# A change to a kernel

A Trainium2 kernel in raw Bass. Each change is traced through the code before it is run; then its result is given, and at the end why.

## The inputs

The reference program's inputs, by name, type and shape:

~~~text
x: float32 [8, 1024, 128]
adj: float32 [1024, 1024]
L0_gnn_W1: float32 [256, 128]
L0_gnn_b1: float32 [256]
L0_gnn_g1: float32 [256]
L0_gnn_be1: float32 [256]
L0_gnn_W2: float32 [128, 256]
L0_gnn_b2: float32 [128]
L0_gnn_g2: float32 [128]
L0_gnn_be2: float32 [128]
L1_gnn_W: float32 [128, 128]
L1_gnn_b_lin: float32 [128]
L1_gnn_b: float32 [128]
L2_gnn_W1: float32 [128, 128]
L2_gnn_b1: float32 [128]
L2_gnn_W2: float32 [128, 128]
L2_gnn_b2: float32 [128]
L3_gnn_W: float32 [128, 128]
L3_gnn_a: float32 [256, 1]
~~~

## The kernel

This version passes the check below. Parts that the changes do not touch are left out, as marked.

~~~python
from contextlib import ExitStack, contextmanager
import concourse.bass as bass
from concourse import mybir
ALU = mybir.AluOpType
ACT = mybir.ActivationFunctionType
F32 = mybir.dt.float32
BF16 = mybir.dt.bfloat16
AX_X = mybir.AxisListType.X
P = 128
N = 1024
NT = N // P
RETIRED = []
@contextmanager
def semaphore(nc, name):
# ... lines 15 to 21 left out
def load_adjacency(nc, S, adj, tag="0"):
    with semaphore(nc, "adj_loaded" + tag) as adj_loaded, nc.Block() as block:
        @block.sync
        def _(sp):
            for h in range(4):
                sp.dma_start(S["adj"][:, 2 * h:2 * h + 2, :],
                             adj.rearrange("(t p) n -> p t n", p=P)[:, 2 * h:2 * h + 2, :]).then_inc(adj_loaded, 16)
            sp.wait_ge(adj_loaded, 64)
def build_constants(nc, S):
    with semaphore(nc, "filled") as filled, semaphore(nc, "selected") as selected, nc.Block() as block:
        @block.gpsimd
        def _(pool):
            nc.gpsimd.memset(S["ident"][:, :], 0.0).then_inc(filled, 1)
            nc.gpsimd.memset(S["ones"][:, :], 1.0).then_inc(filled, 1)
            pool.wait_ge(filled, 2)
            nc.gpsimd.affine_select(out=S["ident"][:, :], in_=S["ident"][:, :], compare_op=ALU.not_equal, fill=1.0,
                                    base=0, pattern=[[-1, P]], channel_multiplier=1).then_inc(selected, 1)
            pool.wait_ge(selected, 1)
            nc.gpsimd.tensor_copy(S["ident16"][:, :], S["ident"][:, :]).then_inc(filled, 1)
            pool.wait_ge(filled, 3)
def clear_reflectors(nc, S):
    with semaphore(nc, "v_cleared") as v_cleared, nc.Block() as block:
        @block.vector
        def _(dve):
            nc.vector.memset(S["V"][:, :, :], 0.0).then_inc(v_cleared, 1)
            dve.wait_ge(v_cleared, 1)
def build_laplacian(nc, S, gcn=False):
    A, L, ident = S["adj"], S["L"], S["ident"]
    with ExitStack() as ctx:
        tag = "g" if gcn else "l"
        sem = lambda n: ctx.enter_context(semaphore(nc, tag + n))
        turned = [ctx.enter_context(nc.psum_tensor(f"{tag}lap_turned{k}", [P, 2, 512], F32)) for k in range(2)]
        drow = ctx.enter_context(nc.psum_tensor(tag + "lap_drow", [P, 2, 512], F32))
        st = ctx.enter_context(nc.sbuf_tensor(tag + "lap_stat", [P, 12, NT], F32))
        junk = ctx.enter_context(nc.sbuf_tensor(tag + "lap_junk", [P, N], F32))
        dg = ctx.enter_context(nc.sbuf_tensor(tag + "lap_diag", [P, NT, P], F32))
        rows, cols, diag, deg, root, rinv, tmp, half, pos, dd = (st[:, i, :] for i in range(10))
        tr_done, tr_copied, summed, deg_ready, root_ready, dg_ready, row_ready = map(
            sem, ("lap_tr_done", "lap_tr_copied", "lap_summed", "lap_deg_ready", "lap_root_ready", "lap_dg_ready", "lap_row_ready"))
        chain = sem("lap_chain")
        block = ctx.enter_context(nc.Block())
        @block.tensor
        def _(pe):
            for t in range(NT):
                if t >= 2:
                    pe.wait_ge(tr_copied, t - 1)
                for s in range(NT):
                    last = nc.tensor.transpose(turned[t % 2][:, s // 4, (s % 4) * P:(s % 4) * P + P],
                                               A[:, s, t * P:(t + 1) * P], ident[:, :])
                last.then_inc(tr_done, 1)
            pe.wait_ge(dg_ready, NT)
            for t in range(NT):
                last = nc.tensor.matmul(drow[:, t // 4, (t % 4) * P:(t % 4) * P + P], S["ones"][:, :], dg[:, t, :],
                                        start=True, stop=True)
            last.then_inc(row_ready, 1)
        @block.scalar
        def _(act):
            for t in range(NT):
                act.wait_ge(tr_done, t + 1)
                nc.scalar.activation(L[:, t, :], turned[t % 2][:, :, :].rearrange("p a c -> p (a c)"), ACT.Copy).then_inc(tr_copied, 1)
            act.wait_ge(deg_ready, 1)
            nc.scalar.activation(root, deg, ACT.Sqrt).then_inc(root_ready, 1)
# ... lines 84 to 86 left out
            def link(ins):
                n[0] += 1
                ins.then_inc(chain, 1)
                dve.wait_ge(chain, n[0])
# ... lines 91 to 131 left out
def tridiagonalise(nc, S):
    A, V, ident, ones = S["L"], S["V"], S["ident"], S["ones"]
    dB, eB, hinv = S["dB"], S["eB"], S["hinv"]
    with ExitStack() as ctx:
        sem = lambda n: ctx.enter_context(semaphore(nc, "tri_" + n))
        sb = lambda n, s, d=F32: ctx.enter_context(nc.sbuf_tensor("tri_" + n, s, d))
        ps = lambda n, s: ctx.enter_context(nc.psum_tensor("tri_" + n, s, F32))
# ... lines 139 to 164 left out
        block = ctx.enter_context(nc.Block())
# ... lines 166 to 212 left out
        def _(pe):
# ... lines 214 to 218 left out
            for k, (b, it0, cnt, s0, s1) in enumerate(bodies):
                T = NT - b
                with pe.Fori(0, cnt) as it:
# ... lines 222 to 224 left out
                    for s in range(s0, s1):
                        r = s - s0
                        hot = Hw[:, s, 0:1].broadcast_to([P, 32])
                        def product(t):
                            for g in range(4):
                                cols = A[:, b + t, b * P:N].rearrange("p (c m) -> p c m", m=P)[:, :, 32 * g:32 * g + 32]
# ... lines 231 to 322 left out
        def _(dve):
            V_ = nc.vector
# ... lines 325 to 335 left out
            for k, (b, it0, cnt, s0, s1) in enumerate(bodies):
                T = NT - b
                act_t = slice(b, NT)
                with dve.Fori(0, cnt) as it:
# ... lines 340 to 349 left out
                    for s in range(s0, s1):
# ... lines 351 to 359 left out
                        V_.tensor_tensor_reduce(out=x2[:, act_t], in0=X, in1=X, scale=1.0, scalar=0.0, op0=ALU.mult, op1=ALU.add,
                                                accum_out=part[:, 0:1]).then_inc(norm_part, 1)
                        dve.wait_ge(pivot_ready, r + 1)
                        k_sg = mark(V_.tensor_scalar(sg[:, :], pivot(s)[:, 1:2], 0.0, -0.5, ALU.is_ge, ALU.add))
                        def turn():
                            dve.wait_ge(mv_ready, r + 1)
                            return mark(V_.transpose(tr[:, 0:T * 32], y[:, 0:T * 32]))
                        dve.wait_ge(root_ready, r + 1)
                        kk = mark(V_.reciprocal(rt[:, :], mu[:, :]))
                        ins = V_.tensor_scalar(f1, pivot(s)[:, 1:2], pivot(s)[:, 1:2], sigma, ALU.mult, ALU.is_lt)
# ... lines 370 to 403 left out
                        V_.scalar_tensor_tensor(out=x3[:, act_t], in0=tm, scalar=c4, in1=gx[:, act_t], op0=ALU.mult, op1=ALU.mult,
                                                accum_out=kp[:, 0:1]).then_inc(kappa_part, 1)
# ... lines 406 to 469 left out
NB = 8
D = 128
GR = NB * NT
def flat(ap):
    return ap.rearrange("p a c -> p (a c)")
def norm_relu(nc, S, tag):
    x, h = S["x"], S["h"]
    with ExitStack() as ctx:
        sem = lambda n: ctx.enter_context(semaphore(nc, f"ln{tag}_" + n))
        sb = lambda n, s: ctx.enter_context(nc.sbuf_tensor(f"ln{tag}_" + n, s, F32))
        tot = sb("tot", [P, GR]); mean = sb("mean", [P, GR]); ss = sb("ss", [P, GR]); var = sb("var", [P, GR])
        root = sb("root", [P, GR]); inv = sb("inv", [P, GR]); sq = sb("sq", [P, 2, NT, D])
        chain, centred, squared, summed, var_ready, root_ready = map(
            sem, ("chain", "centred", "squared", "summed", "var_ready", "root_ready"))
        block = ctx.enter_context(nc.Block())
        bc = lambda a, k=D: a.unsqueeze(2).broadcast_to([P, a.shape[1], k])
        @block.scalar
        def _(act):
            for b in range(NB):
                act.wait_ge(centred, b + 1)
                if b >= 2:
                    act.wait_ge(summed, b - 1)
                nc.scalar.activation(sq[:, b % 2, :, :], h[:, b * NT:(b + 1) * NT, :], ACT.Square).then_inc(squared, 1)
            act.wait_ge(var_ready, 1)
            nc.scalar.activation(root[:, :], var[:, :], ACT.Sqrt).then_inc(root_ready, 1)
# ... lines 495 to 498 left out
            def link(ins):
                n[0] += 1
                ins.then_inc(chain, 1)
                dve.wait_ge(chain, n[0])
# ... lines 503 to 525 left out
def load_rows(nc, S, x):
    with semaphore(nc, "x_loaded") as x_loaded, nc.Block() as block:
        @block.sync
        def _(sp):
            for b in range(NB):
                sp.dma_start(S["x"][:, b * NT:(b + 1) * NT, :], x[b].rearrange("(t p) d -> p t d", p=P)).then_inc(x_loaded, 16)
            sp.wait_ge(x_loaded, 16 * NB)
def store_rows(nc, S, out):
    with semaphore(nc, "out_stored") as out_stored, nc.Block() as block:
        @block.sync
        def _(sp):
            for b in range(NB):
                sp.dma_start(out[b].rearrange("(t p) d -> p t d", p=P), S["x"][:, b * NT:(b + 1) * NT, :]).then_inc(out_stored, 16)
            sp.wait_ge(out_stored, 16 * NB)
def gcn_layer(nc, S, prm):
    x, h, aT = S["x"], S["h"], S["aT"]
    F2, CH, NC = 2, 512, 2 * NB
    with ExitStack() as ctx:
        sem = lambda n: ctx.enter_context(semaphore(nc, "gcn_" + n))
        sb = lambda n, s: ctx.enter_context(nc.sbuf_tensor("gcn_" + n, s, F32))
        w1 = sb("w1", [P, F2, D]); w1T = sb("w1T", [D, F2, P]); w2 = sb("w2", [P, F2 * P]); w2T = sb("w2T", [P, F2, D])
        vec = sb("vec", [P, 3, F2]); vec2 = sb("vec2", [P, 3, 1])
        hb = sb("hb", [P, NT, D]); ag = sb("ag", [P, 2, CH]); z = sb("z", [P, F2, NB * N])
        st = sb("st", [P, F2, NC, 6]); mv = sb("mv", [P, F2, 2]); var = sb("var", [P, F2]); root = sb("root", [P, F2])
# ... lines 550 to 557 left out
        block = ctx.enter_context(nc.Block())
        @block.sync
        def _(sp):
            sp.dma_start(w1[:, :, :], prm["L0_gnn_W1"].rearrange("(f p) d -> p f d", p=P)).then_inc(loaded, 16)
            sp.dma_start(w2[:, :], prm["L0_gnn_W2"]).then_inc(loaded, 16)
            for i, k in enumerate(("b1", "g1", "be1")):
                for f in range(F2):
                    sp.dma_start(vec[:, i, f:f + 1], prm["L0_gnn_" + k][f * P:(f + 1) * P].rearrange("(p o) -> p o", o=1)).then_inc(loaded, 16)
            for i, k in enumerate(("b2", "g2", "be2")):
                sp.dma_start(vec2[:, i, :], prm["L0_gnn_" + k].rearrange("(p o) -> p o", o=1)).then_inc(loaded, 16)
        @block.gpsimd
        def _(pool):
            pool.sem_inc(agg_done, 2)
            with pool.Fori(0, NB) as b:
                pool.wait_ge(agg_done, 2 * b + 2)
                nc.gpsimd.tensor_copy(hb[:, :, :], h[:, bass.ds(b * NT, NT), :]).then_inc(hb_ready, 1)
        @block.tensor
        def _(pe):
            pe.wait_ge(loaded, 176)
            for f in range(F2):
                nc.tensor.transpose(psT[0][:, f, :], w1[:, f, :], S["ident"][:, :]).then_inc(w_turned, 1)
                nc.tensor.transpose(psT[0][:, 2 + f, :], w2[:, f * P:(f + 1) * P], S["ident"][:, :]).then_inc(w_turned, 1)
            pe.wait_ge(w_ready, 2)
            with pe.Fori(0, NB) as b:
                pe.wait_ge(hb_ready, b + 1)
                for c in range(2):
                    pe.wait_ge(agg_copied, 2 * b + (c + 1))
                    for t in range(NT):
                        last = nc.tensor.matmul(psA[c][:, :], hb[:, t, :], aT[:, t, c * CH:(c + 1) * CH], start=(t == 0), stop=(t == NT - 1))
# ... lines 587 to 592 left out
            for i in range(NC):
# ... lines 594 to 598 left out
                last.then_inc(o_done, 1)
            for i in range(NC):
# ... lines 601 to 603 left out
                for s in range(4):
                    last = nc.tensor.transpose(psT[i % 2][:, s, :], z[:, 0, i * CH + s * P:i * CH + (s + 1) * P], S["ident"][:, :])
                last.then_inc(t_done, 1)
        def evac(act, i):
            act.wait_ge(o_done, i + 1)
            nc.scalar.activation(z[:, 0, i * CH:(i + 1) * CH], psZ[i % 4][:, :], ACT.Identity, bias=vec2[:, 0, 0:1]).then_inc(o_copied, 1)
        @block.scalar
        def _(act):
            act.sem_inc(agg_copied, 2)
            act.sem_inc(z_copied, 4)
            act.sem_inc(z_done, 4)
            with act.Fori(0, NB) as b:
                for c in range(2):
                    act.wait_ge(agg_done, 2 * b + (c + 3))
                    act.wait_ge(z_done, 4 * b + (2 * c + 2))
                    nc.scalar.activation(ag[:, c, :], psA[c][:, :], ACT.Copy).then_inc(agg_copied, 1)
                for c in range(2):
                    for f in range(F2):
                        act.wait_ge(z_done, 4 * b + (2 * c + f + 5))
                        nc.scalar.activation(z[:, f, bass.ds(b * N + c * CH, CH)], psZ[2 * c + f][:, :], ACT.Identity,
                                             bias=vec[:, 0, f:f + 1]).then_inc(z_copied, 1)
# ... lines 625 to 627 left out
            for i in range(NC):
                for f in range(F2):
                    zc = z[:, f, i * CH:(i + 1) * CH]
                    nc.scalar.activation(zc, zc, ACT.Relu, bias=bi[:, f:f + 1], scale=sc[:, f:f + 1]).then_inc(relu_done, 1)
# ... lines 632 to 637 left out
            for i in range(NC):
                zc = z[:, 0, i * CH:(i + 1) * CH]
                nc.scalar.activation(zc, zc, ACT.Identity, bias=bi[:, 0:1], scale=sc[:, 0:1]).then_inc(y_done, 1)
        @block.vector
        def _(dve):
            V = nc.vector
            n = [0]
            def link(ins):
                n[0] += 1
                ins.then_inc(chain, 1)
                dve.wait_ge(chain, n[0])
            def affine(F, gamma, beta, k):
                V.tensor_scalar(var[:, 0:F], mv[:, 0:F, 1], EPS, None, ALU.add).then_inc(var_ready, 1)
                dve.wait_ge(root_ready, k + 1)
                link(V.reciprocal(inv[:, 0:F], root[:, 0:F]))
                link(V.tensor_tensor(inv[:, 0:F], inv[:, 0:F], var[:, 0:F], ALU.mult))
                link(V.tensor_tensor(inv[:, 0:F], inv[:, 0:F], root[:, 0:F], ALU.add))
                link(V.tensor_scalar(inv[:, 0:F], inv[:, 0:F], 0.5, None, ALU.mult))
                link(V.reciprocal(inv[:, 0:F], inv[:, 0:F]))
                V.tensor_tensor(sc[:, 0:F], inv[:, 0:F], gamma, ALU.mult).then_inc(aff_ready, 1)
                dve.wait_ge(aff_ready, 2 * k + 1)
                link(V.tensor_tensor(inv[:, 0:F], mv[:, 0:F, 0], sc[:, 0:F], ALU.mult))
                V.tensor_tensor(bi[:, 0:F], beta, inv[:, 0:F], ALU.subtract).then_inc(aff_ready, 1)
                dve.wait_ge(aff_ready, 2 * k + 2)
            dve.wait_ge(w_turned, 4)
            V.tensor_copy(w1T[:, :, :], psT[0][:, 0:2, :]).then_inc(w_ready, 1)
            V.tensor_copy(w2T[:, :, :], psT[0][:, 2:4, :]).then_inc(w_ready, 1)
            with dve.Fori(0, NB) as b:
                for c in range(2):
                    for f in range(F2):
                        dve.wait_ge(z_copied, 4 * b + (2 * c + f + 5))
                        V.bn_stats(st[:, f, bass.ds(b * 2 + c, 1), :].rearrange("p o s -> p (o s)"), z[:, f, bass.ds(b * N + c * CH, CH)]).then_inc(z_stat, 1)
            dve.wait_ge(z_stat, 4 * NB)
            for f in range(F2):
                link(V.bn_aggr(mv[:, f, :], st[:, f, :, :].rearrange("p c s -> p (c s)")))
            dve.wait_ge(loaded, 176)
            affine(F2, vec[:, 1, :], vec[:, 2, :], 0)
            for i in range(NC):
                dve.wait_ge(o_copied, i + 1)
                V.bn_stats(st[:, 0, i, :], z[:, 0, i * CH:(i + 1) * CH]).then_inc(z_stat, 1)
            dve.wait_ge(z_stat, 4 * NB + NC)
            link(V.bn_aggr(mv[:, 0, :], st[:, 0, :, :].rearrange("p c s -> p (c s)")))
            affine(1, vec2[:, 1, :], vec2[:, 2, :], 1)
            for i in range(NC):
                dve.wait_ge(t_done, i + 1)
                V.tensor_tensor(x[:, 4 * i:4 * i + 4, :], x[:, 4 * i:4 * i + 4, :], psT[i % 2][:, :, :], ALU.add).then_inc(t_added, 1)
            dve.wait_ge(t_added, NC)
def attention_layer(nc, S, prm, dot):
# ... lines 686 to 707 stand in the diff
            if dot:
                sp.dma_start(wt[:, :], prm["L1_gnn_W"]).then_inc(loaded, 16)
                sp.dma_start(cols[:, 0:1], prm["L1_gnn_b_lin"].rearrange("(p o) -> p o", o=1)).then_inc(loaded, 16)
                sp.dma_start(rows[:, 0, :], row(prm["L1_gnn_b_lin"])).then_inc(loaded, 16)
                sp.dma_start(rows[:, 1, :], row(prm["L1_gnn_b"])).then_inc(loaded, 16)
            else:
# ... lines 714 to 815 stand in the diff
            dve.wait_ge(loaded, 64)
            if dot:
                V.tensor_tensor(x[:, :, :], x[:, :, :], rows[:, 1, :].unsqueeze(1).broadcast_to([P, GR, D]), ALU.add).then_inc(chain, 1)
            else:
# ... lines 820 to 876 stand in the diff
        sem = lambda n: ctx.enter_context(semaphore(nc, "spec_" + n))
        sb = lambda n, s: ctx.enter_context(nc.sbuf_tensor("spec_" + n, s, F32))
        ps = lambda n, s: ctx.enter_context(nc.psum_tensor("spec_" + n, s, F32))
        w1 = sb("w1", [P, D]); w2 = sb("w2", [P, D]); b1 = sb("b1", [P, 1]); b2 = sb("b2", [P, D])
        hb = sb("hb", [P, NT, D]); ag = sb("ag", [P, 2, 512]); zz = sb("zz", [P, 2, 512])
        psA = [ps(f"psA{k}", [P, 512]) for k in range(2)]; psZ = [ps(f"psZ{k}", [P, 512]) for k in range(2)]
        psO = [ps(f"psO{k}", [P, 4, D]) for k in range(2)]; psY = [ps(f"psY{k}", [P, 4, D]) for k in range(2)]
        names = ("loaded", "hb_ready", "a_done", "a_copied", "z_done", "z_copied", "o_done", "o_copied", "y_done", "y_added")
        loaded, hb_ready, a_done, a_copied, z_done, z_copied, o_done, o_copied, y_done, y_added = (sem(k) for k in names)
        block = ctx.enter_context(nc.Block())
        @block.sync
        def _(sp):
            sp.dma_start(w1[:, :], prm["L2_gnn_W1"]).then_inc(loaded, 16)
            sp.dma_start(w2[:, :], prm["L2_gnn_W2"]).then_inc(loaded, 16)
            sp.dma_start(b1[:, :], prm["L2_gnn_b1"].rearrange("(p o) -> p o", o=1)).then_inc(loaded, 16)
            sp.dma_start(b2[:, :], prm["L2_gnn_b2"].rearrange("(o d) -> o d", o=1).broadcast_to([P, D])).then_inc(loaded, 16)
        @block.gpsimd
        def _(pool):
            pool.sem_inc(a_done, 2)
            with pool.Fori(0, NB) as b:
                pool.wait_ge(a_done, b * 2 + 2)
                nc.gpsimd.tensor_copy(hb[:, :, :], h[:, bass.ds(b * NT, NT), :]).then_inc(hb_ready, 1)
        @block.tensor
        def _(pe):
            pe.wait_ge(loaded, 64)
            with pe.Fori(0, NB) as b:
                pe.wait_ge(hb_ready, b + 1)
                for c in range(2):
                    for t in range(NT):
                        last = nc.tensor.matmul(psA[c][:, :], hb[:, t, :], U[:, t, c * 512:(c + 1) * 512], start=(t == 0), stop=(t == NT - 1))
                    last.then_inc(a_done, 1)
                for c in range(2):
                    pe.wait_ge(a_copied, b * 2 + (c + 1))
                    nc.tensor.matmul(psZ[c][:, :], w1[:, :], ag[:, c, :], start=True, stop=True).then_inc(z_done, 1)
                for c in range(2):
                    pe.wait_ge(z_copied, b * 2 + (c + 1))
                    for u in range(4):
                        last = nc.tensor.matmul(psO[c][:, u, :], zz[:, c, u * P:(u + 1) * P], w2[:, :], start=True, stop=True)
                    last.then_inc(o_done, 1)
# ... lines 916 to 927 left out
        def _(act):
            act.wait_ge(loaded, 64)
            with act.Fori(0, NB) as b:
                for c in range(2):
                    act.wait_ge(a_done, b * 2 + (c + 3))
                    nc.scalar.activation(ag[:, c, :], psA[c][:, :], ACT.Copy).then_inc(a_copied, 1)
                for c in range(2):
                    act.wait_ge(z_done, b * 2 + (c + 1))
                    nc.scalar.activation(zz[:, c, :], psZ[c][:, :], ACT.Relu, bias=b1[:, 0:1]).then_inc(z_copied, 1)
        @block.vector
        def _(dve):
            V = nc.vector
            dve.wait_ge(loaded, 64)
            with dve.Fori(0, NB) as b:
                for c in range(2):
                    dve.wait_ge(o_done, b * 2 + (c + 1))
                    V.tensor_tensor(h[:, bass.ds(b * NT + 4 * c, 4), :], psO[c][:, :, :], b2[:, :].unsqueeze(1).broadcast_to([P, 4, D]), ALU.add).then_inc(o_copied, 1)
# ... lines 945 to 953 left out
def turn_matrix(nc, S, src, dst, tag):
    with ExitStack() as ctx:
# ... lines 956 to 958 left out
        block = ctx.enter_context(nc.Block())
        @block.tensor
        def _(pe):
            for t in range(NT):
                if t >= 4:
                    pe.wait_ge(copied[t % 2], (t - 4) // 2 + 1)
                for s in range(NT):
                    last = nc.tensor.transpose(pst[t % 4][:, s // 4, (s % 4) * P:(s % 4 + 1) * P], src[:, s, t * P:(t + 1) * P], S["ident"][:, :])
                last.then_inc(done, 1)
        @block.scalar
        def _(act):
            for t in range(0, NT, 2):
                act.wait_ge(done, t + 1)
                nc.scalar.activation(dst[:, t, :], flat(pst[t % 4][:, :, :]), ACT.Copy).then_inc(copied[0], 1)
        @block.vector
        def _(dve):
            for t in range(1, NT, 2):
                dve.wait_ge(done, t + 1)
                nc.vector.tensor_copy(dst[:, t, :], flat(pst[t % 4][:, :, :])).then_inc(copied[1], 1)
def back_transform(nc, S):
    V_, U = S["V"], S["U"]
    with ExitStack() as ctx:
        sem = lambda n: ctx.enter_context(semaphore(nc, "bt_" + n))
        sb = lambda n, s: ctx.enter_context(nc.sbuf_tensor("bt_" + n, s, F32))
# ... lines 983 to 986 left out
        names = ("rooted", "scaled", "gram_done", "tri_ready", "chain", "mm", "cp", "vt_done", "vt_copied", "c_done", "c_copied", "u_done", "u_sub", "sel")
        rooted, scaled, gram_done, tri_ready, chain, mm, cp, vt_done, vt_copied, c_done, c_copied, u_done, u_sub, sel = (sem(k) for k in names)
        ident = S["ident"]
        block = ctx.enter_context(nc.Block())
# ... lines 991 to 1038 left out
        def _(pool):
            for b in range(NT):
                nc.gpsimd.tensor_copy(one[:, b, :], ident[:, :]).then_inc(sel, 1)
            pool.wait_ge(chain, 1)
            nc.gpsimd.affine_select(out=lowP[:, 0, :, :], in_=inv[:, 1, :, :], compare_op=ALU.is_gt, fill=0.0, base=0,
                                    pattern=[[0, NT], [-1, P]], channel_multiplier=1).then_inc(tri_ready, 1)
            nc.gpsimd.affine_select(out=upN[:, 0, :, :], in_=inv[:, 1, :, :], compare_op=ALU.is_gt, fill=0.0, base=0,
                                    pattern=[[0, NT], [1, P]], channel_multiplier=-1).then_inc(tri_ready, 1)
        @block.scalar
        def _(act):
            nc.scalar.activation(root[:, :], S["hinv"][:, :], ACT.Sqrt).then_inc(rooted, 1)
            for i, b in enumerate(reversed(range(NT))):
                act.wait_ge(vt_done, i + 1)
                nc.scalar.activation(vT[:, i % 2, b * P:N], flat(psG[0][:, :, :])[:, b * P:N], ACT.Copy).then_inc(vt_copied, 1)
# ... lines 1053 to 1093 left out
GRP = 8
# ... lines 1095 to 1097 left out
def eigenvalues(nc, S):
    dB, eB, nep, ne2p, lam, ident = S["dB"], S["eB"], S["nep"], S["ne2p"], S["lam"], S["ident"]
# ... lines 1100 to 1109 left out
    with ExitStack() as ctx:
        sem = lambda n: ctx.enter_context(semaphore(nc, "ev_" + n))
        sb = lambda n, s, d=F32: ctx.enter_context(nc.sbuf_tensor("ev_" + n, s, d))
# ... lines 1113 to 1132 left out
        block = ctx.enter_context(nc.Block())
        halves = (slice(0, W),)
        @block.gpsimd
        def _(pool):
            nc.gpsimd.iota(frac[:, :, :], pattern=[[0, B], [1, PTS]], base=1, channel_multiplier=0,
                           allow_small_or_imprecise_dtypes=True).then_inc(tables, 1)
            nc.gpsimd.iota(kth[:, :], pattern=[[P, B]], base=-N, channel_multiplier=2,
                           allow_small_or_imprecise_dtypes=True).then_inc(tables, 1)
            nc.gpsimd.iota(kth8[:, :], pattern=[[2 * P, NT]], base=-N, channel_multiplier=2,
                           allow_small_or_imprecise_dtypes=True).then_inc(tables, 1)
            nc.gpsimd.iota(grid[:, :], pattern=[[1, W]], base=1, channel_multiplier=W,
                           allow_small_or_imprecise_dtypes=True).then_inc(tables, 1)
            nc.gpsimd.memset(none[:, :], 0.0).then_inc(tables, 1)
            nc.gpsimd.memset(flat1[:, :], 1.0).then_inc(tables, 1)
# ... lines 1147 to 1199 left out
        def _(dve):
            n = [0]
            def link(ins):
                n[0] += 1
                ins.then_inc(setup, 1)
                dve.wait_ge(setup, n[0])
# ... lines 1206 to 1238 left out
            for q in range(NPASS):
# ... lines 1240 to 1249 left out
                with dve.Fori(0, NG // PACK) as it:
# ... lines 1251 to 1261 left out
                    for y in range(PACK):
                        z = y % 2
                        for s in range(GRP):
# ... lines 1265 to 1270 left out
                            for c, h in enumerate(halves):
                                after(ku[c])
                                ins = V.scalar_tensor_tensor(out=seq[:, z, s + 2, h], in0=seq[:, z, s, h], scalar=ne2G[:, i:i + 1], in1=u[:, h],
# ... lines 1274 to 1280 left out
                        for c, h in enumerate(halves):
                            after(ready[c])
                            ins = V.tensor_reduce(mx[:, h], seq[:, z, GRP:GRP + 2, h].rearrange("p s w -> p w s"), AX_X, ALU.max, apply_absolute_value=True)
# ... lines 1284 to 1317 left out
                for c in range(0, FILLS, 2):
                    dve.wait_ge(spread_ready, c + 1)
                    for t in range(NT):
                        link(V.scalar_tensor_tensor(out=junkV[:, :], in0=spread[c % 4], scalar=kth8[:, t:t + 1], in1=flat1[:, :], op0=ALU.is_le, op1=ALU.mult,
                                                    accum_out=below[:, t, c:c + 1]))
# ... lines 1323 to 1338 left out
SEG = 16
SCALE = 4.0
NSEG = N // SEG
def eigenvectors(nc, S):
# ... lines 1343 to 1345 left out
    with ExitStack() as ctx:
        sem = lambda n: ctx.enter_context(semaphore(nc, "vec_" + n))
        sb = lambda n, s, d=F32: ctx.enter_context(nc.sbuf_tensor("vec_" + n, s, d))
# ... lines 1349 to 1367 left out
        chain, tables, gamma_ready, abs_ready, right_ready, right_scaled, z_ready, norm_ready, root_ready, factor_ready, scaled = map(
            sem, ("chain", "tables", "gamma_ready", "abs_ready", "right_ready", "right_scaled", "z_ready", "norm_ready", "root_ready", "factor_ready", "scaled"))
        block = ctx.enter_context(nc.Block())
# ... lines 1371 to 1373 left out
        def _(pool):
            nc.gpsimd.iota(rev[:, :, :], pattern=[[-1, SEG], [-SEG, J]], base=N, channel_multiplier=0, allow_small_or_imprecise_dtypes=True).then_inc(tables, 1)
            nc.gpsimd.iota(crow[:, :], pattern=[[-SEG, J + 1]], base=N, channel_multiplier=0, allow_small_or_imprecise_dtypes=True).then_inc(tables, 1)
            nc.gpsimd.memset(muF[:, :, :], 1.0).then_inc(tables, 1)
            nc.gpsimd.memset(muB[:, :, :], 1.0).then_inc(tables, 1)
# ... lines 1379 to 1395 left out
        def _(dve):
# ... lines 1397 to 1403 left out
            def link(ins):
                after(mark(ins))
# ... lines 1406 to 1443 left out
            rows = lambda a: a.unsqueeze(1).broadcast_to([P, SEG, NT, J])
# ... lines 1445 to 1448 left out
            for rnd in range(2):
# ... lines 1450 to 1564 left out
                if rnd == 0:
# ... lines 1566 to 1579 left out
                    for t in range(NT):
# ... lines 1581 to 1583 left out
                        mark(V.tensor_tensor_reduce(out=row(R_, t), in0=row(D_, t), in1=rev[:, :, :], scale=1.0, scalar=0.0, op0=ALU.mult, op1=ALU.max,
                                                    accum_out=rk[:, t:t + 1]))
# ... lines 1586 to 1593 left out
                for t in range(NT):
                    for v, m in ((D_, 0), (E_, 1)):
                        mark(V.scalar_tensor_tensor(out=row(R_, t), in0=rev[:, :, :], scalar=rk[:, t:t + 1], in1=row(v, t), op0=ALU.is_equal, op1=ALU.mult,
                                                    accum_out=LR[:, m, t:t + 1]))
# ... lines 1598 to 1623 left out
            G, G2, ya, yb = (a[:, :, 0:J - 1] for a in (t1, t2, t3, t4))
# ... lines 1625 to 1655 left out
def program(nc, x, adj, prm, out):
    RETIRED.clear()
    with ExitStack() as ctx:
        sb = lambda n, s, d=F32: ctx.enter_context(nc.sbuf_tensor(n, s, d))
        mat = lambda n, k=N: nc.sbuf_tensor(n, [P, NT, k], F32)
        S = {"ident": sb("ident", [P, P]), "ident16": sb("ident16", [P, P], BF16), "ones": sb("ones", [P, P]), "deg": sb("deg", [P, NT]),
             "x": sb("x", [P, GR, D])}
        load_rows(nc, S, x)
        build_constants(nc, S)
        with mat("adj0") as a:
            S["adj"] = a
            load_adjacency(nc, S, adj)
            with mat("aT") as aT:
# ... lines 1669 to 1671 left out
                with nc.sbuf_tensor("h0", [P, GR, D], F32) as h:
# ... lines 1673 to 1675 left out
            with nc.sbuf_tensor("h1", [P, GR, D], F32) as h:
# ... lines 1677 to 1736 left out
~~~

## The check

Each version is built for the chip and then run in the instruction-level simulator with its race detector on. The run must end, and the outputs must be finite and agree with the reference within bounds. A version can fail by a data race, a semaphore race, a deadlock, NaN or inf, wrong values, a read of memory that it has not written, or a refusal by the build. The simulator fills memory that was never written with NaN and refuses most reads of bytes that still belong to an earlier tile.

## Change 1, to the kernel above

~~~diff
--- before.py
+++ after.py
@@ -686,22 +686,26 @@
     x, h, adj, ident = S["x"], S["h"], S["adj"], S["ident"]
     tag = "dot_" if dot else "gat_"
     T = NT
+    ALL = NB * T
     with ExitStack() as ctx:
         sem = lambda n: ctx.enter_context(semaphore(nc, tag + n))
         sb = lambda n, s: ctx.enter_context(nc.sbuf_tensor(tag + n, s, F32))
         ps = lambda n, s: ctx.enter_context(nc.psum_tensor(tag + n, s, F32))
         wt = sb("wt", [P, D]); cols = sb("cols", [P, 2]); rows = sb("rows", [P, 2, D]); rep = sb("rep", [P, P])
-        hb = sb("hb", [P, NT, D]); hT = sb("hT", [P, N]); gT = sb("gT", [P, N]); g = sb("g", [P, NT, D])
+        hT = sb("hT", [P, N]); gT = sb("gT", [P, 2, N]); g = sb("g", [P, 2, NT, D])
         z = sb("z", [P, 2, N]); m = sb("m", [P, N]); s = sb("s", [P, 2, N]); pr = sb("pr", [P, 2, N]); pT = sb("pT", [P, 2, NT, P])
-        tiny = sb("tiny", [P, 1]); mx = sb("mx", [P, NT]); nm = sb("nm", [P, NT]); sm = sb("sm", [P, NT]); ri = sb("ri", [P, NT]); s1 = sb("s1", [P, NT]); s2 = sb("s2", [P, N])
+        tiny = sb("tiny", [P, 1]); mx = sb("mx", [P, NT]); nm = sb("nm", [P, NT]); sm = sb("sm", [P, NT]); ri = sb("ri", [P, NT]); s1 = sb("s1", [P, 2, NT]); s2 = sb("s2", [P, 2, N])
         psS = ps("psS", [P, 2, 512]); psW = ps("psW", [P, 2, 512]); psP = [ps(f"psP{k}", [P, 512]) for k in range(2)]
         psO = ps("psO", [P, 512]); ps1 = ps("ps1", [P, 512])
-        names = ("loaded", "hb_ready", "h_turned", "hT_copied", "g_done", "g_copied", "gT_done", "gT_copied", "sc_done", "sc_read",
+        names = ("loaded", "h_turned", "hT_copied", "g_done", "g_copied", "gT_done", "gT_copied", "sc_done", "sc_read",
                  "mx_ready", "ex_ready", "p_turned", "p_copied", "o_done", "o_added", "chain", "s1_done", "s1_copied", "rep_ready",
-                 "z_ready", "z_read", "s2_copied")
-        (loaded, hb_ready, h_turned, hT_copied, g_done, g_copied, gT_done, gT_copied, sc_done, sc_read, mx_ready, ex_ready,
-         p_turned, p_copied, o_done, o_added, chain, s1_done, s1_copied, rep_ready, z_ready, z_read, s2_copied) = (sem(k) for k in names)
+                 "z_ready", "z_read", "s2_done", "s2_copied")
+        (loaded, h_turned, hT_copied, g_done, g_copied, gT_done, gT_copied, sc_done, sc_read, mx_ready, ex_ready,
+         p_turned, p_copied, o_done, o_added, chain, s1_done, s1_copied, rep_ready, z_ready, z_read, s2_done, s2_copied) = (sem(k) for k in names)
         block = ctx.enter_context(nc.Block())
+        PE_PARTS = {1: "turn h", 3: "g", 5: "gT", 6: "sums"}
+        ACT_PARTS = {2: "hT", 5: "gT", 6: "s2"}
+        DVE_PARTS = {4: "g", 6: "s1"}
         @block.sync
         def _(sp):
             row = lambda a: a.rearrange("(o d) -> o d", o=1).broadcast_to([P, D])
@@ -714,102 +718,118 @@
                 sp.dma_start(wt[:, :], prm["L3_gnn_W"]).then_inc(loaded, 16)
                 sp.dma_start(cols[:, 0:1], prm["L3_gnn_a"][0:P, :]).then_inc(loaded, 16)
                 sp.dma_start(cols[:, 1:2], prm["L3_gnn_a"][P:2 * P, :]).then_inc(loaded, 32)
-        @block.gpsimd
-        def _(pool):
-            pool.sem_inc(h_turned, 1)
-            with pool.Fori(0, NB) as b:
-                pool.wait_ge(h_turned, b + 1)
-                nc.gpsimd.tensor_copy(hb[:, :, :], h[:, bass.ds(b * NT, NT), :]).then_inc(hb_ready, 1)
         @block.tensor
         def _(pe):
             pe.wait_ge(loaded, 64)
             if not dot:
                 pe.wait_ge(rep_ready, 1)
-            with pe.Fori(0, NB) as b:
-                pe.wait_ge(hb_ready, b + 1)
-                for t in range(NT):
-                    last = nc.tensor.transpose(psW[:, t // 4, (t % 4) * P:(t % 4 + 1) * P], hb[:, t, :], ident[:, :])
-                last.then_inc(h_turned, 1)
-                pe.wait_ge(hT_copied, b + 1)
-                for t in range(NT):
-                    last = nc.tensor.matmul(psW[:, t // 4, (t % 4) * P:(t % 4 + 1) * P], hT[:, t * P:(t + 1) * P], wt[:, :], start=True, stop=True)
-                last.then_inc(g_done, 1)
-                pe.wait_ge(g_copied, b + 1)
-                for c in range(2):
-                    last = nc.tensor.matmul(psW[:, c, :], wt[:, :], hT[:, c * 512:(c + 1) * 512], start=True, stop=True)
-                last.then_inc(gT_done, 1)
-                pe.wait_ge(gT_copied, b + 1)
-                def scores(t):
-                    if t:
-                        pe.wait_ge(sc_read, b * T + t)
+            def part(b, what):
+                if what == "turn h":
+                    if b:
+                        pe.wait_ge(gT_copied, b)
+                    for t in range(NT):
+                        last = nc.tensor.transpose(psW[:, t // 4, (t % 4) * P:(t % 4 + 1) * P], h[:, b * NT + t, :], ident[:, :])
+                    last.then_inc(h_turned, 1)
+                elif what == "g":
+                    pe.wait_ge(hT_copied, b + 1)
+                    for t in range(NT):
+                        last = nc.tensor.matmul(psW[:, t // 4, (t % 4) * P:(t % 4 + 1) * P], hT[:, t * P:(t + 1) * P], wt[:, :], start=True, stop=True)
+                    last.then_inc(g_done, 1)
+                elif what == "gT":
+                    pe.wait_ge(g_copied, b + 1)
                     for c in range(2):
-                        last = nc.tensor.matmul(psS[:, c, :], gT[:, t * P:(t + 1) * P], gT[:, c * 512:(c + 1) * 512], start=True, stop=True)
-                    last.then_inc(sc_done, 1)
-                def turn(t):
-                    pe.wait_ge(ex_ready, b * T + (t + 1))
-                    for k in range(2):
-                        if t:
-                            pe.wait_ge(p_copied, b * (2 * T) + (2 * t - 1 + k))
-                        for u in range(4):
-                            last = nc.tensor.transpose(psP[k][:, u * P:(u + 1) * P], pr[:, t % 2, (4 * k + u) * P:(4 * k + u + 1) * P], ident[:, :])
-                        last.then_inc(p_turned, 1)
-                def weigh(t):
-                    pe.wait_ge(p_copied, b * (2 * T) + (2 * t + 2))
-                    if t:
-                        pe.wait_ge(o_added, b * T + t)
-                    for u in range(NT):
-                        last = nc.tensor.matmul(psO[:, 0:D], pT[:, t % 2, u, :], g[:, u, :], start=(u == 0), stop=(u == NT - 1))
-                    last.then_inc(o_done, 1)
-                if dot:
-                    scores(0)
-                else:
+                        last = nc.tensor.matmul(psW[:, c, :], wt[:, :], hT[:, c * 512:(c + 1) * 512], start=True, stop=True)
+                    last.then_inc(gT_done, 1)
+                elif not dot:
+                    pe.wait_ge(gT_copied, b + 1)
+                    if b:
+                        pe.wait_ge(s1_copied, b)
+                        pe.wait_ge(s2_copied, b)
                     for t in range(NT):
-                        last = nc.tensor.matmul(ps1[:, t:t + 1], gT[:, t * P:(t + 1) * P], cols[:, 0:1], start=True, stop=True)
+                        last = nc.tensor.matmul(ps1[:, t:t + 1], gT[:, b % 2, t * P:(t + 1) * P], cols[:, 0:1], start=True, stop=True)
                     last.then_inc(s1_done, 1)
                     for c in range(2):
-                        last = nc.tensor.matmul(psS[:, c, :], rep[:, :], gT[:, c * 512:(c + 1) * 512], start=True, stop=True)
-                    last.then_inc(sc_done, 1)
-                for t in range(T):
-                    if dot and t + 1 < T:
-                        scores(t + 1)
-                    turn(t)
-                    if t:
-                        weigh(t - 1)
-                weigh(T - 1)
-                pe.wait_ge(o_added, b * T + T)
+                        last = nc.tensor.matmul(psS[:, c, :], rep[:, :], gT[:, b % 2, c * 512:(c + 1) * 512], start=True, stop=True)
+                    last.then_inc(s2_done, 1)
+            def scores(G):
+                b, t = divmod(G, T)
+                if t == 0:
+                    pe.wait_ge(gT_copied, b + 1)
+                if G:
+                    pe.wait_ge(sc_read, G)
+                for c in range(2):
+                    last = nc.tensor.matmul(psS[:, c, :], gT[:, b % 2, t * P:(t + 1) * P], gT[:, b % 2, c * 512:(c + 1) * 512], start=True, stop=True)
+                last.then_inc(sc_done, 1)
+            def turn(G):
+                pe.wait_ge(ex_ready, G + 1)
+                for k in range(2):
+                    if G:
+                        pe.wait_ge(p_copied, 2 * G - 1 + k)
+                    for u in range(4):
+                        last = nc.tensor.transpose(psP[k][:, u * P:(u + 1) * P], pr[:, G % 2, (4 * k + u) * P:(4 * k + u + 1) * P], ident[:, :])
+                    last.then_inc(p_turned, 1)
+            def weigh(G):
+                pe.wait_ge(p_copied, 2 * G + 2)
+                if G:
+                    pe.wait_ge(o_added, G)
+                for u in range(NT):
+                    last = nc.tensor.matmul(psO[:, 0:D], pT[:, G % 2, u, :], g[:, G // T % 2, u, :], start=(u == 0), stop=(u == NT - 1))
+                last.then_inc(o_done, 1)
+            for what in PE_PARTS.values():
+                part(0, what)
+            if dot:
+                scores(0)
+            for G in range(ALL):
+                if dot and G + 1 < ALL:
+                    scores(G + 1)
+                turn(G)
+                if G:
+                    weigh(G - 1)
+                if G + T < ALL and G % T in PE_PARTS:
+                    part(G // T + 1, PE_PARTS[G % T])
+            weigh(ALL - 1)
         @block.scalar
         def _(act):
-            with act.Fori(0, NB) as b:
-                act.wait_ge(h_turned, b + 2)
-                nc.scalar.activation(hT[:, :], flat(psW[:, :, :]), ACT.Copy).then_inc(hT_copied, 1)
-                act.wait_ge(gT_done, b + 1)
-                if dot:
-                    nc.scalar.activation(gT[:, :], flat(psW[:, :, :]), ACT.Identity, bias=cols[:, 0:1]).then_inc(gT_copied, 1)
-                else:
-                    nc.scalar.activation(gT[:, :], flat(psW[:, :, :]), ACT.Copy).then_inc(gT_copied, 1)
-                    act.wait_ge(sc_done, b + 1)
-                    nc.scalar.activation(s2[:, :], flat(psS[:, :, :]), ACT.Copy).then_inc(s2_copied, 1)
+            def part(b, what):
+                if what == "hT":
+                    act.wait_ge(h_turned, b + 1)
+                    nc.scalar.activation(hT[:, :], flat(psW[:, :, :]), ACT.Copy).then_inc(hT_copied, 1)
+                elif what == "gT":
+                    act.wait_ge(gT_done, b + 1)
+                    if dot:
+                        nc.scalar.activation(gT[:, b % 2, :], flat(psW[:, :, :]), ACT.Identity, bias=cols[:, 0:1]).then_inc(gT_copied, 1)
+                    else:
+                        nc.scalar.activation(gT[:, b % 2, :], flat(psW[:, :, :]), ACT.Copy).then_inc(gT_copied, 1)
+                elif not dot:
+                    act.wait_ge(s2_done, b + 1)
+                    nc.scalar.activation(s2[:, b % 2, :], flat(psS[:, :, :]), ACT.Copy).then_inc(s2_copied, 1)
+            def add(G):
+                b, t = divmod(G, T)
+                if t == 0:
                     act.wait_ge(s1_copied, b + 1)
                     act.wait_ge(s2_copied, b + 1)
-                def add(t):
-                    if t >= 2:
-                        act.wait_ge(z_read, b * T + (t - 1))
-                    nc.scalar.activation(z[:, t % 2, :], s2[:, :], ACT.Identity, bias=s1[:, t:t + 1]).then_inc(z_ready, 1)
-                if not dot:
-                    add(0)
-                    add(1)
-                for t in range(T):
-                    act.wait_ge(mx_ready, b * T + (t + 1))
-                    if t >= 2:
-                        act.wait_ge(p_turned, b * (2 * T) + (2 * t - 2))
-                    nc.scalar.activation(pr[:, t % 2, :], s[:, t % 2, :], ACT.Exp, bias=nm[:, t:t + 1], accum_out=sm[:, t:t + 1]).then_inc(ex_ready, 1)
-                    if not dot and t + 2 < T:
-                        add(t + 2)
-                    for k in range(2):
-                        act.wait_ge(p_turned, b * (2 * T) + (2 * t + k + 1))
-                        if k == 0 and t >= 2:
-                            act.wait_ge(o_done, b * T + (t - 1))
-                        nc.scalar.activation(flat(pT[:, t % 2, 4 * k:4 * k + 4, :]), psP[k][:, :], ACT.Copy).then_inc(p_copied, 1)
+                if G >= 2:
+                    act.wait_ge(z_read, G - 1)
+                nc.scalar.activation(z[:, G % 2, :], s2[:, b % 2, :], ACT.Identity, bias=s1[:, b % 2, t:t + 1]).then_inc(z_ready, 1)
+            for what in ACT_PARTS.values():
+                part(0, what)
+            if not dot:
+                add(0)
+                add(1)
+            for G in range(ALL):
+                act.wait_ge(mx_ready, G + 1)
+                if G >= 2:
+                    act.wait_ge(p_turned, 2 * G - 2)
+                nc.scalar.activation(pr[:, G % 2, :], s[:, G % 2, :], ACT.Exp, bias=nm[:, G % T:G % T + 1], accum_out=sm[:, G % T:G % T + 1]).then_inc(ex_ready, 1)
+                if not dot and G + 2 < ALL:
+                    add(G + 2)
+                for k in range(2):
+                    act.wait_ge(p_turned, 2 * G + k + 1)
+                    if k == 0 and G >= 2:
+                        act.wait_ge(o_done, G - 1)
+                    nc.scalar.activation(flat(pT[:, G % 2, 4 * k:4 * k + 4, :]), psP[k][:, :], ACT.Copy).then_inc(p_copied, 1)
+                if G + T < ALL and G % T in ACT_PARTS:
+                    part(G // T + 1, ACT_PARTS[G % T])
         @block.vector
         def _(dve):
             V = nc.vector
@@ -820,57 +840,63 @@
                 V.tensor_scalar(rep[:, :], S["ones"][:, :], cols[:, 1:2], None, ALU.mult).then_inc(rep_ready, 1)
                 V.tensor_scalar(adj[:, :, :], adj[:, :, :], 0.0, -1e30, ALU.is_equal, ALU.mult).then_inc(chain, 1)
             dve.wait_ge(chain, 1)
-            LINKS = 4 * T if dot else 4 * T
-            with dve.Fori(0, NB) as b:
-                k = [1]
-                def link(ins):
-                    k[0] += 1
-                    ins.then_inc(chain, 1)
-                    dve.wait_ge(chain, b * LINKS + k[0])
-                dve.wait_ge(g_done, b + 1)
+            k = [1]
+            def link(ins):
+                k[0] += 1
+                ins.then_inc(chain, 1)
+                dve.wait_ge(chain, k[0])
+            def part(b, what):
+                if what == "g":
+                    dve.wait_ge(g_done, b + 1)
+                    if dot:
+                        V.tensor_tensor(g[:, b % 2, :, :], psW[:, :, :].rearrange("p a (c d) -> p (a c) d", d=D),
+                                        rows[:, 0, :].unsqueeze(1).broadcast_to([P, NT, D]), ALU.add).then_inc(g_copied, 1)
+                    else:
+                        V.tensor_copy(g[:, b % 2, :, :], psW[:, :, :].rearrange("p a (c d) -> p (a c) d", d=D)).then_inc(g_copied, 1)
+                elif not dot:
+                    dve.wait_ge(s1_done, b + 1)
+                    V.tensor_copy(s1[:, b % 2, :], ps1[:, 0:T]).then_inc(s1_copied, 1)
+            def process(G):
+                t = G % T
+                st = s[:, G % 2, :]
                 if dot:
-                    V.tensor_tensor(g[:, :, :], psW[:, :, :].rearrange("p a (c d) -> p (a c) d", d=D),
-                                    rows[:, 0, :].unsqueeze(1).broadcast_to([P, NT, D]), ALU.add).then_inc(g_copied, 1)
+                    dve.wait_ge(sc_done, G + 1)
+                    if G >= 2:
+                        dve.wait_ge(ex_ready, G - 1)
+                    V.tensor_tensor(st, flat(psS[:, :, :]), adj[:, t, :], ALU.mult).then_inc(sc_read, 1)
+                    dve.wait_ge(sc_read, G + 1)
+                    link(V.tensor_scalar(m[:, :], st, 0.0, -1e16, ALU.is_equal, ALU.mult))
+                    V.memset(tiny[:, :], 0.0)
+                    link(V.tensor_tensor_reduce(out=st, in0=st, in1=m[:, :], scale=1.0, scalar=-3e38, op0=ALU.add, op1=ALU.max, accum_out=mx[:, t:t + 1]))
                 else:
-                    V.tensor_copy(g[:, :, :], psW[:, :, :].rearrange("p a (c d) -> p (a c) d", d=D)).then_inc(g_copied, 1)
-                    dve.wait_ge(s1_done, b + 1)
-                    V.tensor_copy(s1[:, :], ps1[:, 0:T]).then_inc(s1_copied, 1)
-                def process(t):
-                    st = s[:, t % 2, :]
-                    if dot:
-                        dve.wait_ge(sc_done, b * T + (t + 1))
-                        if t >= 2:
-                            dve.wait_ge(ex_ready, b * T + (t - 1))
-                        V.tensor_tensor(st, flat(psS[:, :, :]), adj[:, t, :], ALU.mult).then_inc(sc_read, 1)
-                        dve.wait_ge(sc_read, b * T + (t + 1))
-                        link(V.tensor_scalar(m[:, :], st, 0.0, -1e16, ALU.is_equal, ALU.mult))
-                        V.memset(tiny[:, :], 0.0)
-                        link(V.tensor_tensor_reduce(out=st, in0=st, in1=m[:, :], scale=1.0, scalar=-3e38, op0=ALU.add, op1=ALU.max, accum_out=mx[:, t:t + 1]))
-                    else:
-                        dve.wait_ge(z_ready, b * T + (t + 1))
-                        link(V.scalar_tensor_tensor(out=m[:, :], in0=z[:, t % 2, :], scalar=0.2, in1=z[:, t % 2, :], op0=ALU.mult, op1=ALU.max))
-                        if t >= 2:
-                            dve.wait_ge(ex_ready, b * T + (t - 1))
-                        V.memset(tiny[:, :], 0.0)
-                        V.tensor_tensor_reduce(out=st, in0=m[:, :], in1=adj[:, t, :], scale=1.0, scalar=-3e38, op0=ALU.add, op1=ALU.max,
-                                               accum_out=mx[:, t:t + 1]).then_inc(z_read, 1)
-                        dve.wait_ge(z_read, b * T + (t + 1))
-                        link(V.tensor_scalar(mx[:, t:t + 1], mx[:, t:t + 1], 1.0, None, ALU.mult))
-                    V.tensor_scalar(nm[:, t:t + 1], mx[:, t:t + 1], -1.0, None, ALU.mult).then_inc(mx_ready, 1)
-                def collect(t):
-                    dve.wait_ge(ex_ready, b * T + (t + 1))
-                    link(V.reciprocal(ri[:, t:t + 1], sm[:, t:t + 1]))
-                    dve.wait_ge(o_done, b * T + (t + 1))
-                    xg = x[:, bass.ds(b * NT + t, 1), :].rearrange("p o d -> p (o d)")
-                    V.scalar_tensor_tensor(out=xg, in0=psO[:, 0:D], scalar=ri[:, t:t + 1], in1=xg, op0=ALU.mult, op1=ALU.add).then_inc(o_added, 1)
-                for t in range(T):
-                    process(t)
-                    if t >= 2:
-                        collect(t - 2)
-                collect(T - 2)
-                collect(T - 1)
-                while k[0] < LINKS + 1:
-                    link(V.tensor_scalar(mx[:, 0:1], mx[:, 0:1], 1.0, None, ALU.mult))
+                    dve.wait_ge(z_ready, G + 1)
+                    link(V.scalar_tensor_tensor(out=m[:, :], in0=z[:, G % 2, :], scalar=0.2, in1=z[:, G % 2, :], op0=ALU.mult, op1=ALU.max))
+                    if G >= 2:
+                        dve.wait_ge(ex_ready, G - 1)
+                    V.memset(tiny[:, :], 0.0)
+                    V.tensor_tensor_reduce(out=st, in0=m[:, :], in1=adj[:, t, :], scale=1.0, scalar=-3e38, op0=ALU.add, op1=ALU.max,
+                                           accum_out=mx[:, t:t + 1]).then_inc(z_read, 1)
+                    dve.wait_ge(z_read, G + 1)
+                    link(V.tensor_scalar(mx[:, t:t + 1], mx[:, t:t + 1], 1.0, None, ALU.mult))
+                V.tensor_scalar(nm[:, t:t + 1], mx[:, t:t + 1], -1.0, None, ALU.mult).then_inc(mx_ready, 1)
+            def collect(G):
+                t = G % T
+                dve.wait_ge(ex_ready, G + 1)
+                link(V.reciprocal(ri[:, t:t + 1], sm[:, t:t + 1]))
+                dve.wait_ge(o_done, G + 1)
+                xg = x[:, G, :]
+                V.scalar_tensor_tensor(out=xg, in0=psO[:, 0:D], scalar=ri[:, t:t + 1], in1=xg, op0=ALU.mult, op1=ALU.add).then_inc(o_added, 1)
+            for what in DVE_PARTS.values():
+                part(0, what)
+            for G in range(ALL):
+                process(G)
+                if G >= 2:
+                    collect(G - 2)
+                if G + T < ALL and G % T in DVE_PARTS:
+                    part(G // T + 1, DVE_PARTS[G % T])
+            collect(ALL - 2)
+            collect(ALL - 1)
+            dve.wait_ge(o_added, ALL)
 def spectral_layer(nc, S, prm):
     x, h, U, UT = S["x"], S["h"], S["U"], S["UT"]
     with ExitStack() as ctx:
~~~

### Trace

**1. The hunks in order.**
- Allocation hunk: `ALL = NB * T` (64) is new and `hb` goes. `gT`, `g`, `s1`, `s2` gain a leading dimension of 2, indexed by `b % 2`. Semaphore `hb_ready` goes and `s2_done` comes. Three tables give the loop positions: `PE_PARTS`, `ACT_PARTS`, `DVE_PARTS`.
- The GpSimd block with the copy into `hb` goes, together with its `sem_inc(h_turned, 1)`.
- Tensor block: the `Fori` over batches becomes an unrolled loop over G = 0..63. Functions `part`, `scores`, `turn` and `weigh` touch `psW`, `ps1`, `psS`, `psP`, `psO`.
- Scalar block: the same unrolling, with `part`, `add`, the exponent and the copies into `pT`. It touches `hT`, `gT`, `s2`, `z`, `pr`, `sm`.
- Vector block: the same unrolling, with `part`, `process` and `collect`. The padding links go, and `chain` now counts straight on from 1.

**2. Space and banks.** `hb` gives back 4096 bytes. `gT`, `g` and `s2` each take 4096 more, and `s1` takes 32 more. Growth is about 8 KiB per partition. The layer's own tensors sum to roughly 66 KiB, beside `x`, `h` and `adj` at 32 KiB each, so about 162 KiB. What else is live at the call is left out, so the full total cannot be formed. PSUM is unchanged: 2 + 2 + 2 + 1 + 1 = 8 banks.

**3. Is `h_turned` still consistent without the preset of 1?** The scalar wait was `b + 2`. It is now `act.wait_ge(h_turned, b + 1)`, and the only increment is one per batch from the tensor engine. For b = 0 it waits for 1 and for b = 7 it waits for 8. The numbers agree. No wait on `hb_ready` remains.

**4. Reuse of `psW` and `hT`.** Can the transposes of batch 1 overwrite `psW` too early? "turn h" waits `gT_copied >= b`. With b = 1 this is 1, which is batch 0's last read of `psW`. "g" waits `hT_copied` b + 1 and "gT" waits `g_copied` b + 1, so each of the three uses of `psW` is read before the next one starts. `hT` is overwritten only after `h_turned` reaches b + 1. Those transposes come after the `gT` matmuls of batch b - 1, and the Trainium skill's TensorE page says matmuls complete in program order. This closes.

**5. The two slots of `g` and `gT`.** Batch 2 writes `g[:, 0]` on the vector engine at the end of loop G = 12. Its last earlier reader is `weigh(7)`. In loop 12, `collect(10)` has already waited `o_done >= 11`, so `weigh(10)` is done and the slot is free. Batch 2 writes `gT[:, 0]` at loop 13 after `gT_done >= 3`. In tensor program order that matmul follows `scores(7)` and batch 0's sums. Both slots are ordered.

**6. Counts in the G loop.**
- `turn(G)` waits `p_copied >= 2G - 1 + k`: for G = 1 this is 1 and 2, for G = 63 it is 125 and 126. Each is the copy of the same `psP[k]` one tile earlier.
- The exponent at G waits `p_turned >= 2G - 2`, which covers the reader of `pr` slot G - 2.
- The first copy into `pT` waits `o_done >= G - 1`, so `weigh(G - 2)` is done.
- `process(G)` waits `ex_ready >= G - 1`, which frees `s[:, G % 2]` and also `nm` column t, last read at G - 8.
- `weigh(G)` waits `o_added >= G`, which frees `psO`.
- `chain` starts at 1 and `k = [1]` matches it.

All hold.

**7. Does the dot path stall at a batch boundary?**
- Tensor loop 1 ends with "turn h" of batch 1, and scalar loop 2 ends with its `hT` copy.
- Tensor loop 3 ends with "g". Vector loop 4 copies it after `collect(2)`, which needs `weigh(2)` from tensor loop 3, placed before the part.
- Tensor loop 5 ends with "gT", and scalar loop 5 ends with the copy. In between, the tensor engine needs `ex_ready >= 6`, `p_copied >= 10` and `o_added >= 4`, all from instructions ahead of those parts.
- `scores(8)` at tensor loop 7 waits `gT_copied >= 2`, given at scalar loop 5.

No cycle appears with `dot` true, and `add` is not called there.

**8. Does the other path stall?** With `dot` false, batch 1's sums come from the tensor engine at the end of loop 6: `last.then_inc(s1_done, 1)` and `last.then_inc(s2_done, 1)`. Reaching them takes `turn(6)`, with `ex_ready >= 7`, and `weigh(5)`, with `p_copied >= 12` and `o_added >= 5`. All of these are met. For k = 0 and 1, `turn(6)` also needs `p_copied` 11 and 12, given in scalar loop 5. So `s2_done` can reach 2.

Who needs `s2_copied >= 2`? `add(G + 2)` is called in the scalar loop after the exponent and before the two `pT` copies. The trips are:
- Before the loop, `part(0, "s2")` makes `s2_copied` 1. `add(0)` passes with waits of 1, and `add(1)` has t = 1 and no such waits.
- G = 0..5 call `add(2)` to `add(7)`, where t is 2 to 7. The waits under `if t == 0:` are skipped.
- G = 6 calls `add(8)`. `divmod(8, 8)` gives b = 1, t = 0. It issues `act.wait_ge(s1_copied, 2)` and `act.wait_ge(s2_copied, 2)`.

**9. Who makes `s2_copied` 2?** Its only increment is in the scalar engine's own `part`: `nc.scalar.activation(s2[:, b % 2, :], flat(psS[:, :, :]), ACT.Copy).then_inc(s2_copied, 1)`. For batch 1 it is called by `if G + T < ALL and G % T in ACT_PARTS: part(G // T + 1, ACT_PARTS[G % T])`. The key is 6, so it comes at the end of the same loop G = 6, behind `add(8)` and both `pT` copies. `s2_copied` is 1 when the scalar stream stands at the wait for 2, and the only instruction that raises it lies behind that wait in the same stream. The skill's PSUM page states that the ScalarE queue is strict FIFO, so nothing overtakes.

**10. Could another engine release it?** The vector engine reaches 2 on `s1_copied` at its loop 6, since `s1_done` is given. Nothing but the scalar engine touches `s2_copied`. The tensor engine then stands in loop 7 at `ex_ready >= 8`, and the vector engine soon waits for work that the scalar engine owes. All three stay there for good, on any schedule.

**11. Remaining places in this path.** `psS` is rewritten for batch b only after `s2_copied >= b`, and `ps1` only after `s1_copied >= b`. `s1` and `s2` slots of batch 2 follow readers two batches back. `z` waits `z_read >= G - 1`. These accesses are ordered and give no earlier fault.

**12. Weighing.** The dot path traces clean. The path with `dot` false is the one that loads `L3_gnn_W`. Its call is among the left-out lines, but the parameter and the weights exist for it. There the scalar engine should wait for its own later increment at G = 6, with certainty. The forecast is a deadlock, with no data fault met before it.

Verdict before the run: it deadlocks (chance of passing: 3 in 100).

### Result

The version deadlocked.

~~~text
DeadlockException: Deadlock detected!
simulate(): machine quiescent with 6 timeline(s) still parked — deadlock:
  Core 0: ACT waits for an instruction of its own.
  The program has branches, so an instruction said to be still to come may never run.
  Core 0: ACT is stuck at I-57360 (EventSemaphore, just before kernel.py:813): gat_s2_copied (Sem153) is 1 and must be >= 2. ACT I-57368 (Activation, kernel.py:805) would add 1, but comes 5 instructions after this wait, on the same engine; 6 more instructions would add to it.
  Core 0: PE is stuck at I-55873 (EventSemaphore, just before kernel.py:769): gat_ex_ready (Sem114) is 7 and must be >= 8. ACT I-57371 (Activation, kernel.py:823) would add 1, but comes 7 instructions after I-57360, where ACT is stuck; 56 more instructions would add to it.
  Core 0: SP is stuck at I-58991 (EventSemaphore, just before kernel.py:538): barrier_Pool_Activation_PE_DVE_SP_release (Sem97) is 0 and must be >= 1. PL I-58994 (EventSemaphore) would add 4, but comes 1 instruction after I-58993, where PL is stuck; 1 more instruction would add to it.
  Core 0: DVE is stuck at I-58106 (TensorScalarPtr, kernel.py:873): gat_z_ready (Sem150) is 8 and must be >= 9. ACT I-57361 (Activation, kernel.py:813) would add 1, but comes 1 instruction after I-57360, where ACT is stuck; 55 more instructions would add to it.
  ... the rest is left out
~~~

## Trying a fix

Steps 8 and 9 found this: at G = 6, `add(8)` parks ACT with `gat_s2_copied` at 1 against 2, and Activation I-57368, five instructions later on ACT, would raise it. The repair puts `add(G + 2)` behind the copies and `ACT_PARTS`, so the increment precedes its wait.

~~~diff
--- before.py
+++ after.py
@@ -822,6 +822,4 @@
                     act.wait_ge(p_turned, 2 * G - 2)
                 nc.scalar.activation(pr[:, G % 2, :], s[:, G % 2, :], ACT.Exp, bias=nm[:, G % T:G % T + 1], accum_out=sm[:, G % T:G % T + 1]).then_inc(ex_ready, 1)
-                if not dot and G + 2 < ALL:
-                    add(G + 2)
                 for k in range(2):
                     act.wait_ge(p_turned, 2 * G + k + 1)
@@ -831,4 +829,6 @@
                 if G + T < ALL and G % T in ACT_PARTS:
                     part(G // T + 1, ACT_PARTS[G % T])
+                if not dot and G + 2 < ALL:
+                    add(G + 2)
         @block.vector
         def _(dve):
~~~

At G = 6 the `s2` part needs only the sums behind `turn(6)` and `weigh(5)`, so `add(8)` finds both counts at 2. The new risk is a later `z_ready`: `process(G + 1)` needs `add(G + 1)`, issued one loop earlier, and `collect(G - 2)` never needs `add(G + 2)`. Counts and space stay as they were. A fault beyond batch 1 that the deadlock hid is the main remaining doubt, and it is small. Chance of passing: 91 in 100.

The patched version passed the check.

The run confirms that the deadlock is gone and that it hid no other fault that this check finds; the patched version was not run on a chip. The patch cures the fault but adds more order than it needs: only the call with t = 0 has to follow "s2", yet every call of `add(G + 2)` in the loop loses its place ahead of the `pT` copies. "finds both counts at 2" is too strong: ACT may still wait, as DVE raises `s1_copied`.

## Why change 1 failed

The rule comes from the code and the message: a stream cannot pass a wait that only its own later instruction meets. In the kernel before the change, each trip of the `Fori` copied `s2` before `add(0)`, and no `add` looked ahead into the next batch. A chip would hang too, since the PSUM page calls the ScalarE queue strict FIFO (not run).

The trace in hindsight. The forecast was right. Steps 8 and 9 decided the case, and the passing run of the patched version bears them out, since it changed only the place of `add(G + 2)`. One phrase in step 10 is false: "Nothing but the scalar engine touches `s2_copied`". PE waits on it with `pe.wait_ge(s2_copied, b)`; what holds is that only ACT increments it. Step 2 left the space total open, and the simulated run shows that the build accepted the kernel. Step 12 rested on the left-out call with `dot` false, which the `gat_` names confirm.

To carry over. When a batched loop is unrolled and preparation for the next batch is spread over loop positions, compare, per engine, the position of each part with the first look-ahead call such as `add(G + 2)` that waits on it, and check the same positions on the engines that feed the part.
